# A change to a kernel

A Trainium2 kernel in raw Bass. Each change is traced through the code before it is run; then its result is given, and at the end why.

## The inputs

From the reference program:

~~~python
kernel_name = 'mk_decoder_postln_d1_seqx_r4_c6a8c0'
~~~

The reference program's inputs, by name, type and shape:

~~~text
x: float32 [16, 128, 256]
ctx_1024: float32 [16, 128, 256]
L0_attn_w_q: float32 [256, 1024]
L0_attn_w_k: float32 [256, 1024]
L0_attn_w_v: float32 [256, 1024]
L0_attn_w_o: float32 [1024, 256]
L0_xattn_Wq: float32 [256, 1024]
L0_xattn_Wk: float32 [256, 1024]
L0_xattn_Wv: float32 [256, 1024]
L0_xattn_Wo: float32 [1024, 256]
L0_ffn_router_kernel_DE: float32 [256, 8]
L0_ffn_kernel_gating_EDF: float32 [8, 256, 512]
L0_ffn_kernel_up_EDF: float32 [8, 256, 512]
L0_ffn_kernel_down_EFD: float32 [8, 512, 256]
~~~

## The kernel

This version passes the check below. Parts that the changes do not touch are left out, as marked.

~~~python
from contextlib import ExitStack
import concourse.bass as bass
from concourse import mybir
ALU = mybir.AluOpType
ACT = mybir.ActivationFunctionType
AX = mybir.AxisListType
F32 = mybir.dt.float32
F32R = mybir.dt.float32r
BF16 = mybir.dt.bfloat16
P = 128
HEADS = 16
DH = 64
# ... lines 13 to 18 left out
PAIR = 2
# ... lines 20 to 22 left out
RING = 4
# ... lines 24 to 26 left out
class Count:
    def __init__(self, before, first, per):
        self.before, self.first, self.per = before, first, per
    def at(self, it, n):
        if isinstance(it, int) and it == 0:
            return self.before + n
        return it * self.per + (self.before + self.first - self.per + n)
def schedule(cross, first, last):
    slots = [[("Q", 1), ("K", 1)],
# ... lines 36 to 42 left out
    if not first:
        slots[OUT_SLOT] += [("OUT", 0), ("OUT", 1)] if cross else [("OUT", None)]
    if not last:
        slots[5] += [("XT", 0)] + ([("XT", 1)] if cross else [])
    if last:
        slots[6] = []
    return slots
def banked(cross, slots):
    full = [j for s in schedule(cross, False, False) for j in s]
    return [[(j, full.index(j) % 2) for j in s] for s in slots]
def hi_ops(job):
    return {"K": 2, "OUT": 0}.get(job[0], 1)
def attention_stage(nc, ctx, tag, cross, x_dram, kv_dram, w_sb, mask, ident, ident16, psum, sb_of, y_drams, w_ready,
                    each_pass_sync=None, each_pass_vector=None):
    NIT = x_dram.shape[0] // PAIR
    D = x_dram.shape[2]
    KT = D // P
# ... lines 60 to 64 left out
    def sem(name):
        return ctx.enter_context(nc.semaphore(f"{tag}_{name}"))
    x_in, kv_in, res_in = sem("x_in"), sem("kv_in"), sem("res_in")
    job_mm, job_hi, job_free = sem("job_mm"), sem("job_hi"), sem("job_free")
    scores_ready, max_ready, exp_done = sem("scores_ready"), sem("max_ready"), sem("exp_done")
    recip_ready, probs_ready = sem("recip_ready"), sem("probs_ready")
    tr_done, pt_hi_done, pt_lo_done = sem("tr_done"), sem("pt_hi_done"), sem("pt_lo_done")
    pv_done, o_hi_done, o_lo_done = sem("pv_done"), sem("o_hi_done"), sem("o_lo_done")
    var_ready, stats_ready, moments_ready, rstd_ready, y_ready, y_stored = (
        sem("var_ready"), sem("stats_ready"), sem("moments_ready"), sem("rstd_ready"), sem("y_ready"), sem("y_stored"))
# ... lines 75 to 77 left out
    T = sb_of
    wq_hi, wq_lo, wk_hi, wk_lo, wv_hi, wv_lo, wo_hi, wo_lo = w_sb
    job_bank, S, PT, OT = psum
# ... lines 81 to 87 left out
    raw_in = [x_in, kv_in]
    def passes(emit, epilogue, eng):
        emit(0, True, False)
        with eng.Fori(1, NIT - 1) as it:
# ... lines 92 to 112 left out
        before = {}
# ... lines 114 to 118 left out
    def sync_program(sp):
        def xt_jobs(i, first):
            return C_job.at(i, [n for row in numbered(first, False) for n, j, _ in row if j[0] == "XT"][-1] + 1)
        def load_x(i):
            sp.dma_start(raw[0][:, :, :], x_pairs[i]).then_inc(x_in, 16)
            if cross:
                sp.dma_start(raw[1][:, :, :], kv_pairs[i]).then_inc(kv_in, 16)
        def store_y_load_res(i):
            sp.wait_ge(y_ready, i * PAIR)
            for y in y_pairs:
                sp.dma_start(y[i - 1], T["y_out"][:, :, :]).then_inc(y_stored, 16)
            sp.wait_ge(y_stored, i * STORED)
            sp.dma_start(T["x_res"][:, :, :], x_pairs[i]).then_inc(res_in, 16)
        def also(i):
            if each_pass_sync is not None:
                each_pass_sync(sp, i)
        load_x(0)
        sp.dma_start(T["x_res"][:, :, :], x_pairs[0]).then_inc(res_in, 16)
        sp.wait_ge(job_mm, len(PRE) - 2)
        load_x(1)
        sp.wait_ge(job_mm, xt_jobs(0, True))
# ... lines 140 to 143 left out
        with sp.Fori(2, NIT - 1) as i:
            sp.wait_ge(job_mm, xt_jobs(i - 1, False))
# ... lines 146 to 150 left out
        sp.wait_ge(y_ready, NIT * PAIR)
        for y in y_pairs:
            sp.dma_start(y[NIT - 1], T["y_out"][:, :, :]).then_inc(y_stored, 16)
        sp.wait_ge(y_stored, NIT * STORED)
    def tensor_program(pe):
        weight_of = {("Q", 0): 1, ("K", 0): 2, ("V", 0, 0): 3, [j for j in full if j[0] == "OUT"][0]: 4}
        def job_matmuls(job, bank, it, xt_of):
# ... lines 158 to 161 left out
            if kind == "XT":
                src, n = job[1], xt_of
                pe.wait_ge(raw_in[src], 16 * n + 16)
                for k in range(KT):
                    for b in range(PAIR):
                        mm = pe.transpose(ps[:, (k * PAIR + b) * P:(k * PAIR + b + 1) * P],
                                          raw[src][:, b, k * P:(k + 1) * P], ident[:, :])
                return mm
            if kind in "QK":
# ... lines 171 to 173 left out
                for c in range(CHUNKS):
                    cols = slice((g * CHUNKS + c) * P, (g * CHUNKS + c + 1) * P)
                    n = 0
                    for k in range(KT):
                        for w, t in terms(w_hi, w_lo, t_hi, t_lo):
                            mm = pe.matmul(ps[:, c * PAIR * P:(c + 1) * PAIR * P], w[:, k, cols], t[:, k, :],
                                           start=(n == 0), stop=(n == 3 * KT - 1))
                            n += 1
                return mm
            if kind == "V":
                _, b, half = job
                t_hi, t_lo = xT[1]
                n = 0
                for k in range(KT):
                    for t, w in terms(t_hi, t_lo, wv_hi, wv_lo):
                        mm = pe.matmul(ps[:, :], t[:, k, b * P:(b + 1) * P], w[:, k, half * 512:(half + 1) * 512],
                                       start=(n == 0), stop=(n == 3 * KT - 1))
                        n += 1
                return mm
            bs = range(PAIR) if job[1] is None else [job[1]]
            NC = GROUPS * CHUNKS
            for at, b in enumerate(bs):
                n = 0
                for c in range(NC):
                    for o, w in terms(T["oT_hi"], T["oT_lo"], wo_hi, wo_lo):
                        mm = pe.matmul(ps[:, at * D:(at + 1) * D], o[:, c, b, :], w[:, c, :],
                                       start=(n == 0), stop=(n == 3 * NC - 1))
                        n += 1
            return mm
        def qk(it, k):
# ... lines 204 to 207 left out
            if not (isinstance(it, int) and it == 0 and k < 2):
                pe.wait_ge(exp_done, C_unit.at(it, k - 1))
            for c in range(CHUNKS):
                out = S[k % 2][:, c * 2 * P:(c + 1) * 2 * P]
                n = 0
                for q, kk in terms(T["qT_hi"], T["qT_lo"], T["kT_hi"], T["kT_lo"]):
                    mm = pe.matmul(out, q[:, g % 2, c, b, :],
# ... lines 215 to 217 left out
                if not cross:
                    mm = pe.matmul(out, ident16[:, :], mask[:, :], start=False, stop=True)
            mm.then_inc(scores_ready, 1)
        def K_jobs(it):
            first, last = (isinstance(it, int) and it == 0), (isinstance(it, int) and it == NIT - 1)
            out = {0: C_job.at(it, 0)}
            for row in numbered(first, last):
                for n, j, _ in row:
# ... lines 226 to 228 left out
        def transposes(it, k):
            pe.wait_ge(probs_ready, C_unit.at(it, k + 1))
            if not (isinstance(it, int) and it == 0 and k < 2):
                pe.wait_ge(pt_lo_done, C_unit.at(it, k - 1))
            for h in range(UNIT_HEADS):
                mm = pe.transpose(PT[k % 2][:, h * P:(h + 1) * P], T["probs"][:, k % RING, h, :], ident[:, :])
            mm.then_inc(tr_done, 1)
        def pv(it, k):
            g, b = divmod(k % UNITS, PAIR)
            pe.wait_ge(pt_lo_done, C_unit.at(it, k + 1))
            if not (isinstance(it, int) and it == 0 and k < 2):
                pe.wait_ge(o_lo_done, C_unit.at(it, k - 1))
            if k in (0, 1, UNITS // 2, UNITS // 2 + 1):
                first, last = (isinstance(it, int) and it == 0), (isinstance(it, int) and it == NIT - 1)
                n = [n for row in numbered(first, last) for n, j, _ in row
                     if j == ("V", b, k // (UNITS // 2))][0]
                pe.wait_ge(job_free, C_job.at(it, n + 1))
            for c in range(CHUNKS):
                cols = slice((g * CHUNKS + c) * P, (g * CHUNKS + c + 1) * P)
                n = 0
                for v, p in terms(T["v_hi"], T["v_lo"], T["pT_hi"], T["pT_lo"]):
                    mm = pe.matmul(OT[k % 2][:, c * 2 * P:(c + 1) * 2 * P], v[:, b, cols],
# ... lines 251 to 253 left out
            mm.then_inc(pv_done, 1)
        def run_job(it, n, job, bank, before, pre_xt=None):
# ... lines 256 to 304 left out
    def job_dst(job):
# ... lines 306 to 311 left out
        if kind == "V":
            _, b, half = job
# ... lines 314 to 317 left out
    def scalar_program(act):
# ... lines 319 to 330 left out
        def exp(it, k):
            act.wait_ge(max_ready, C_unit.at(it, k + 1))
            if not (isinstance(it, int) and it == 0 and k < RING):
# ... lines 334 to 339 left out
        def pt_hi(it, k):
            act.wait_ge(tr_done, C_unit.at(it, k + 1))
            if not (isinstance(it, int) and it == 0 and k < 2):
# ... lines 343 to 375 left out
    def vector_program(dve):
# ... lines 377 to 387 left out
        def out_part(job, bank, jobs_done, pair):
            bs = list(range(PAIR)) if job[1] is None else [job[1]]
            dve.wait_ge(job_mm, jobs_done)
            dve.wait_ge(res_in, 16 * pair + 16)
            dve.tensor_tensor(T["y_sum"][:, bs[0]:bs[-1] + 1, :],
                              job_bank[bank][:, 0:len(bs) * D].rearrange("p (b d) -> p b d", d=D),
                              T["x_res"][:, bs[0]:bs[-1] + 1, :], ALU.add).then_inc(job_free, 1)
# ... lines 395 to 405 left out
        def neg_max(it, k):
            dve.wait_ge(scores_ready, C_unit.at(it, k + 1))
            dve.tensor_reduce(T["neg_max"][:, k % RING, :], S[k % 2][:, :].rearrange("p (h t) -> p h t", t=P),
                              AX.X, ALU.max, negate=True).then_inc(max_ready, 1)
        def recip(it, k):
            dve.wait_ge(exp_done, C_unit.at(it, k + 1))
            if not (isinstance(it, int) and it == 0 and k < RING):
# ... lines 413 to 462 left out
        def ln_count(it):
            first, last = False, (isinstance(it, int) and it == NIT - 1)
            n = [n for row in numbered(first, last) for n, j, _ in row if j[0] == "OUT"][-1]
# ... lines 466 to 484 left out
    def gpsimd_program(pool):
# ... lines 486 to 490 left out
        def rstd(pair):
            pool.wait_ge(moments_ready, pair * PAIR + PAIR)
            pool.tensor_tensor(T["var_eps"][:, :], T["mv"][:, :, 1], T["eps"][:, :], ALU.add).then_inc(var_ready, 1)
# ... lines 494 to 513 left out
def build(nc, args, out):
    (x, ctxt, a_wq, a_wk, a_wv, a_wo, c_wq, c_wk, c_wv, c_wo, router, w_gate, w_up, w_down) = args
    B, S, D = x.shape
    KT = D // P
    E = HEADS * DH
    NX, _, F = w_gate.shape
    FT = F // P
# ... lines 521 to 526 stand in the diff
    assert B // PAIR == NX and P == S
    x1 = nc.dram_tensor("x1_scratch", (B, S, D), F32).ap()
    x2 = nc.dram_tensor("x2_scratch", (TOK + P, D), F32).ap()
    acc = nc.dram_tensor("acc_scratch", (TOK + P, D), F32).ap()
    slots = nc.dram_tensor("slots_scratch", (TILES * P, META), F32).ap()
    with ExitStack() as ctx:
        def sb(name, shape, dt=F32, stack=ctx):
            return stack.enter_context(nc.sbuf_tensor(name, shape, dt))
        def sem(name):
            return ctx.enter_context(nc.semaphore(name))
        T = {}
        for n in ("x_raw", "c_raw", "x_res", "y_sum", "y_out"):
            T[n] = sb(n, [P, PAIR, D])
        T["neg_max"] = sb("neg_max", [P, RING, UNIT_HEADS])
        T["row_sum"] = sb("row_sum", [P, RING, UNIT_HEADS])
        T["row_inv"] = sb("row_inv", [P, RING, UNIT_HEADS])
        T["bn"] = sb("bn", [P, PAIR, 6])
        T["mv"] = sb("mv", [P, PAIR, 2])
        for n in ("rstd", "var_eps", "minus_half", "eps"):
            T[n] = sb(n, [P, PAIR])
        ident = sb("ident", [P, P])
        ident16 = sb("ident16", [P, P], BF16)
        mask = sb("mask", [P, 2 * P], BF16)
        absmax = sb("absmax", [P, NX, 2])
        def table(name, *shape, dt=F32, stack=ctx):
            return sb(name, [P, *shape], dt, stack)
        wr = table("router_w", KT, NX)
        e_of = table("e_of", NX)
        tie = table("tie", NX)
        below = table("below", NX, NX)
        edges = table("edges", NT)
        tile_no = table("tile_no", TILES)
        earlier = table("earlier", P, dt=BF16)
        ones16 = table("ones16", P, dt=BF16)
# ... lines 561 to 567 stand in the diff
        cmp8 = table("cmp8", NX, NX)
        slot_f = [table(f"slot_f{i}", NT) for i in range(2)]
# ... lines 570 to 576 stand in the diff
            "wmax", "wall", "w_exp", "w_inv", "w_scale", "act_inv"))
        fbn, fmv = table("fbn", 4, 6), table("fmv", 4, 2)
        fvar, frstd, f_half = table("fvar", 4), table("frstd", 4), table("f_half", 4)
        att = ExitStack()
        for n in ("xT", "cT"):
            for part in ("hi", "lo"):
                T[f"{n}_{part}"] = sb(f"{n}_{part}", [P, KT, PAIR * P], F32R, att)
        for part in ("hi", "lo"):
            T[f"qT_{part}"] = sb(f"qT_{part}", [P, 2, CHUNKS, PAIR, P], F32R, att)
            T[f"kT_{part}"] = sb(f"kT_{part}", [P, 2, CHUNKS, PAIR, 2, P], F32R, att)
            T[f"v_{part}"] = sb(f"v_{part}", [P, PAIR, E], F32R, att)
            T[f"pT_{part}"] = sb(f"pT_{part}", [P, 2, UNIT_HEADS, P], F32R, att)
            T[f"oT_{part}"] = sb(f"oT_{part}", [P, E // P, PAIR, P], F32R, att)
        T["probs"] = sb("probs", [P, RING, UNIT_HEADS, P], F32, att)
        raw_w = [sb(f"raw_{n}", [P, KT * E], F32, att) for n in WEIGHT_NAMES]
        w_sb = []
        for n, (a, b) in zip(WEIGHT_NAMES, [(KT, E)] * 3 + [(E // P, D)]):
            w_sb += [sb(f"{n}_hi", [P, a, b], F32R, att), sb(f"{n}_lo", [P, a, b], F32R, att)]
        scan_w = sb("scan_w", [P, 2, KT, F], F32, att)
        att.close()
# ... lines 597 to 604 stand in the diff
        lg, pr, sub, one1, one2, tmp8, tmp8b = (table(n, NT, NX, stack=late) for n in (
            "lg", "pr", "sub", "one1", "one2", "tmp8", "tmp8b"))
        both16 = table("both16", NT, NX, dt=BF16, stack=late)
        pad = [table(f"pad{i}", NT // 2 + NT, NX, stack=late) for i in range(2)]
# ... lines 609 to 622 stand in the diff
        w_in = [[sem(f"{tag}_{n}_in") for n in WEIGHT_NAMES] for tag in ("self", "cross")]
        w_hi_done, w_ready = sem("w_hi_done"), sem("w_ready")
        consts, zeroed, k_zeroed = sem("consts"), sem("zeroed"), sem("k_zeroed")
# ... lines 626 to 632 stand in the diff
        chain, exp1_in, exp1, exp2_in, exp2 = sem("chain"), sem("exp1_in"), sem("exp1"), sem("exp2_in"), sem("exp2")
        picked, ranks, slots_ready, plan_ready = sem("picked"), sem("ranks"), sem("slots_ready"), sem("plan_ready")
# ... lines 635 to 641 stand in the diff
        f_in, f_stats, f_mom, f_var, f_rstd, f_done, f_out = (
            sem("f_in"), sem("f_stats"), sem("f_mom"), sem("f_var"), sem("f_rstd"), sem("f_done"), sem("f_out"))
        def scan_load(sp, i):
            if not (isinstance(i, int) and i == 0):
                sp.wait_ge(scan_done, i)
            for n, w in enumerate((w_gate, w_up)):
                sp.dma_start(scan_w[:, n, :, :], w[i].rearrange("(k p) f -> p k f", p=P)).then_inc(scan_in, 16)
        def scan_max(dve, i):
            dve.wait_ge(scan_in, 32 * i + 32)
            dve.wait_ge(k_zeroed, 2)
            dve.tensor_reduce(absmax[:, i, :] if isinstance(i, int) else
                              absmax[:, bass.ds(i, 1), :].rearrange("p a b -> p (a b)"),
                              scan_w[:, :, :, :].rearrange("p n k f -> p n (k f)"), AX.X, ALU.max,
                              apply_absolute_value=True).then_inc(scan_done, 1)
        self_att = attention_stage(nc, ctx, "self", False, x, x, w_sb, mask, ident, ident16, psum, T, [x1],
                                   (w_ready, 0), scan_load, scan_max)
        cross_att = attention_stage(nc, ctx, "cross", True, x1, ctxt, w_sb, mask, ident, ident16, psum, T,
                                    [t[0:TOK, :].rearrange("(b p) d -> b p d", p=S) for t in (x2, acc)],
                                    (w_ready, 4))
        pe_end_self, pe_end_cross = self_att[5]["pe"], cross_att[5]["pe"]
        def load_weights(eng, ws, w_in):
            for n, w in enumerate(ws):
                k = KT if n < 3 else E // P
                eng.dma_start(raw_w[n][:, :].rearrange("p (k n) -> p k n", k=k),
# ... lines 666 to 673 left out
        def split_lo(dve, stage, n):
            dve.wait_ge(w_hi_done, stage * 4 + n + 1)
            dve.scalar_tensor_tensor(flat(w_sb[2 * n + 1]), raw_w[n][:, :], DH ** -0.5 if n == 0 else 1.0,
                                     flat(w_sb[2 * n]).bitcast(F32), ALU.mult, ALU.subtract).then_inc(w_ready, 1)
        def experts2(t, e):
            return t[:, e, :, :].rearrange("p k n -> p (k n)")
# ... lines 680 to 687 stand in the diff
            load_weights(sp, (a_wq, a_wk, a_wv, a_wo), w_in[0])
            sp.dma_start(wr[:, :, :], router.rearrange("(k p) e -> p k e", p=P)).then_inc(wr_in, 16)
            self_att[0](sp)
            cross_att[0](sp)
            sp.wait_ge(*pe_end_cross)
            sp.dma_start(rows2[:, :, :], x2[0:TOK, :].rearrange("(t p) d -> p t d", p=P)).then_inc(rows_in, 16)
            for e in range(NX):
                if e >= 2:
                    sp.wait_ge(raw_lo, 3 * (e - 1))
# ... lines 697 to 704 stand in the diff
            NC = NT // 4
            for c in range(NC + 1):
                if c < NC:
                    if c >= 2:
                        sp.wait_ge(f_done, 4 * (c - 1))
                    sp.dma_start(fin_in[c % 2][:, :, :], fin_src[c]).then_inc(f_in, 16)
                    sp.wait_ge(f_in, 16 * (c + 1))
                if c >= 1:
                    sp.wait_ge(f_done, 4 * c)
                    if c >= 2:
                        sp.wait_ge(f_out, 16 * (c - 1))
                    sp.dma_start(fin_dst[c - 1], fin_out[(c - 1) % 2][:, :, :]).then_inc(f_out, 16)
            sp.wait_ge(f_out, 16 * NC)
        @block.gpsimd
        def _(pool):
            pool.memset(ident[:, :], 0.0).then_inc(zeroed, 1)
# ... lines 721 to 723 left out
            for m in (ident, ident16):
# ... lines 725 to 748 left out
            for t, pattern, base, per_partition in (
                    (e_of[:, :], [[1, NX]], 0, 0), (tie[:, :], [[-1, NX]], NX, 0),
                    (edges[:, :], [[P, NT]], 0, 0), (tile_no[:, :], [[1, TILES]], 0, 0),
                    (unused[:, :, 1].bitcast(I32), [[0, TILES]], TOK, 1),
                    (meta[0][:, :, 1].bitcast(I32), [[P, NT]], 0, 1),
                    (meta[1][:, :, 1].bitcast(I32), [[P, NT]], 0, 1)):
                pool.iota(t, pattern, base=base, channel_multiplier=per_partition,
                          allow_small_or_imprecise_dtypes=True).then_inc(tables_pool, 1)
                n += 1
                pool.wait_ge(tables_pool, n)
            for t, v in ((below[:, :, :], 1.0), (earlier[:, :], 1.0), (ones16[:, :], 1.0), (zero_row[:, :], 0.0), (unused[:, :, 0], 0.0),
                         (f_half[:, :], -0.5)):
# ... lines 761 to 766 stand in the diff
                               pattern=[[1, P]], channel_multiplier=-1).then_inc(tables_pool, 1)
            n += 2
            pool.wait_ge(tables_pool, n)
            pool.dma_start(slots.rearrange("(j p) c -> p j c", p=P), unused[:, :, :]).then_inc(unused_out, 16)
            pool.dma_start(x2[TOK:TOK + P, :], zero_row[:, :]).then_inc(unused_out, 16)
            pool.dma_start(acc[TOK:TOK + P, :], zero_row[:, :]).then_inc(unused_out, 16)
# ... lines 773 to 775 left out
            pool.partition_all_reduce(wall[:, :], wmax[:, :], P, bass.bass_isa.ReduceOp.max).then_inc(max_all, 1)
            cross_att[4](pool)
            pool.wait_ge(unused_out, 48)
            for which in range(2):
                pool.wait_ge(slots_ready, which + 1)
                for t in range(NT):
                    pool.indirect_dma_start(out=slots, out_offset=bass.IndirectOffsetOnAxis(
# ... lines 783 to 804 stand in the diff
                pool.wait_ge(y_sb, j + 1)
# ... lines 806 to 823 stand in the diff
        @block.scalar
        def _(act):
            split_hi(act, 0)
            self_att[2](act)
            act.wait_ge(*pe_end_self)
            split_hi(act, 1)
            cross_att[2](act)
            act.wait_ge(*pe_end_cross)
            for c in range(NCH):
                for k in range(KT):
                    act.wait_ge(x2T_mm, c * KT + k + 1)
                    if c >= 2 and k == 0:
                        act.wait_ge(log_mm, c - 1)
                    act.activation(x2T[c % 2][:, k, :], psum[0][k][:, :], ACT.Copy).then_inc(x2T_sb, 1)
            act.wait_ge(exp1_in, 1)
            act.activation(pr[:, :, :], sub[:, :, :], ACT.Exp).then_inc(exp1, 1)
# ... lines 840 to 886 stand in the diff
                dve.memset(T[f"kT_{part}"][:, :, :, :, :, :].rearrange("p a c b h t -> p (a c b h t)").bitcast(F32),
                           0.0).then_inc(k_zeroed, 1)
            dve.wait_ge(k_zeroed, 2)
            for n in range(4):
                split_lo(dve, 0, n)
            self_att[3](dve)
# ... lines 893 to 895 left out
            def link(ins):
                done[0] += 1
                ins.then_inc(chain, 1)
                dve.wait_ge(chain, done[0])
            dve.wait_ge(scan_done, NX)
            dve.tensor_reduce(wmax[:, :], absmax[:, :, :].rearrange("p e n -> p n e"), AX.X, ALU.max)\
# ... lines 902 to 904 left out
            link(dve.tensor_single_scalar(w_inv[:, :].bitcast(I32), w_exp[:, :].bitcast(I32), 0x7F800000,
# ... lines 906 to 922 left out
            link(dve.tensor_reduce(col[:, :], lg[:, :, :], AX.X, ALU.max))
            TTs(sub[:, :, :], lg[:, :, :], over(col[:, :]), ALU.subtract).then_inc(exp1_in, 1)
            dve.wait_ge(exp1, 1)
            link(dve.tensor_reduce(col[:, :], pr[:, :, :], AX.X, ALU.add))
            link(dve.reciprocal(col2[:, :], col[:, :]))
            link(TTs(lg[:, :, :], pr[:, :, :], over(col2[:, :]), ALU.mult))
            def pick(probs, top, one):
                link(dve.tensor_reduce(top, probs, AX.X, ALU.max))
                link(TTs(tmp8[:, :, :], probs, over(top), ALU.is_equal))
                link(TTs(tmp8b[:, :, :], tmp8[:, :, :], under(tie[:, :], NT), ALU.mult))
                link(dve.tensor_reduce(col2[:, :], tmp8b[:, :, :], AX.X, ALU.max))
                link(TTs(one, tmp8b[:, :, :], over(col2[:, :]), ALU.is_equal))
            pick(lg[:, :, :], p1[:, :], one1[:, :, :])
            link(dve.scalar_tensor_tensor(sub[:, :, :], one1[:, :, :], -2.0, lg[:, :, :], ALU.mult, ALU.add))
            pick(sub[:, :, :], p2[:, :], one2[:, :, :])
            TTs(both16[:, :, :], one1[:, :, :], one2[:, :, :], ALU.add).then_inc(picked, 1)
            TTs(col[:, :], p2[:, :], p1[:, :], ALU.subtract).then_inc(exp2_in, 1)
            dve.wait_ge(exp2, 1)
            link(dve.tensor_scalar(col2[:, :], wt2[:, :], 1.0, None, ALU.add))
# ... lines 942 to 953 left out
            step = 1
            while step < NT:
                link(TTs(pad[1 - src][:, H:H + NT, :], pad[src][:, H:H + NT, :], pad[src][:, H - step:H + NT - step, :],
                         ALU.add))
                src, step = 1 - src, 2 * step
            total = pad[src][:, H + NT - 1, :]
            link(dve.tensor_copy(ntok[:, :], total))
# ... lines 961 to 967 stand in the diff
            link(TTs(tmp8[:, :, :], tmp8b[:, :, :], under(end_e[:, :], NT), ALU.add))
            for which, one in enumerate((one1, one2)):
                link(TTs(tmp8b[:, :, :], tmp8[:, :, :], one[:, :, :], ALU.mult))
                link(dve.tensor_reduce(slot_f[which][:, :], tmp8b[:, :, :], AX.X, ALU.add))
                dve.tensor_copy(slot_i[which][:, :], slot_f[which][:, :]).then_inc(slots_ready, 1)
            link(TTs(cum1[:, :], cum0[:, :], tiles_e[:, :], ALU.add))
            link(TTs(mine[:, :, :], over(tile_no[:, :]), under(cum0[:, :], TILES), ALU.is_ge))
            link(TTs(mine2[:, :, :], over(tile_no[:, :]), under(cum1[:, :], TILES), ALU.is_ge))
            link(TTs(mine[:, :, :], mine[:, :, :], mine2[:, :, :], ALU.subtract))
            link(TTs(mine2[:, :, :], mine[:, :, :], under(e_of[:, :], TILES), ALU.mult))
            link(dve.tensor_reduce(expert_f[:, :], mine2[:, :, :], AX.X, ALU.add))
            dve.tensor_copy(expert_i[:, :], expert_f[:, :]).then_inc(plan_ready, 1)
            def expert_lo(e):
                for n, w in enumerate((wg, wu)):
                    dve.wait_ge(raw_hi, 3 * e + n + 1)
                    dve.scalar_tensor_tensor(experts2(w[1], e), raw_x[e % 2][n][:, :], w_scale[:, n:n + 1],
                                             experts2(w[0], e), ALU.mult, ALU.subtract).then_inc(raw_lo, 1)
# ... lines 985 to 994 stand in the diff
                                         ALU.mult, ALU.subtract).then_inc(xt_lo, 1)
            def hidden(j, s):
                dve.wait_ge(u_mm, j + 1)
                dve.wait_ge(silu_done, j + 1)
                dve.scalar_tensor_tensor(hid[s][:, :], u_ps[s][:, :], act_inv[:, 1:2], gated[:, :],
                                         ALU.mult, ALU.mult).then_inc(hid_done, 1)
            def turn_h(j):
# ... lines 1002 to 1045 stand in the diff
                for t in range(4):
                    dve.bn_stats(fbn[:, t, :], src[:, t, :]).then_inc(f_stats, 1)
                dve.wait_ge(f_stats, 4 * (c + 1))
                for t in range(4):
                    dve.bn_aggr(fmv[:, t, :], fbn[:, t, :]).then_inc(f_mom, 1)
                dve.wait_ge(f_mom, 4 * (c + 1))
                dve.tensor_scalar(fvar[:, :], fmv[:, :, 1], EPS, None, ALU.add).then_inc(f_var, 1)
# ... lines 1053 to 1055 left out
                for t in range(4):
                    dve.tensor_scalar(fin_out[c % 2][:, t, :], src[:, t, :], fmv[:, t, 0:1], frstd[:, t:t + 1],
                                      ALU.subtract, ALU.mult).then_inc(f_done, 1)
        @block.tensor
        def _(pe):
            def router_chunk(c):
                pe.wait_ge(x2T_sb, (c + 1) * KT)
                if c:
                    pe.wait_ge(log_sb, c)
                for k in range(KT):
                    mm = pe.matmul(psum[3][0][0:NX, :], wr[:, k, :], x2T[c % 2][:, k, :], start=(k == 0),
                                   stop=(k == KT - 1))
                mm.then_inc(log_mm, 1)
# ... lines 1069 to 1074 left out
            for c in range(NCH):
                for k in range(KT):
                    if c:
                        pe.wait_ge(x2T_sb, (c - 1) * KT + k + 1)
                    for t in range(CT):
                        mm = pe.transpose(psum[0][k][:, t * P:(t + 1) * P], rows2[:, c * CT + t, k * P:(k + 1) * P],
                                          ident[:, :])
                    mm.then_inc(x2T_mm, 1)
                if c:
                    router_chunk(c - 1)
            router_chunk(NCH - 1)
            pe.wait_ge(log_sb, NCH)
            for t in range(NT):
                mm = pe.transpose(psum[3][1][:, t * NX:(t + 1) * NX], logT[:, t * P:(t + 1) * P], ident[0:NX, 0:NX])
            mm.then_inc(logits_mm, 1)
            pe.wait_ge(picked, 1)
# ... lines 1091 to 1110 stand in the diff
                    for k in range(KT):
                        for xx, ww in terms(xt16[s][0], xt16[s][1], w[0], w[1]):
                            mm = pe.matmul(ps[:, :], xx[:, k, :], ww[:, bass.ds(e, 1), k, :].rearrange("p a f -> p (a f)"),
# ... lines 1114 to 1129 stand in the diff
                    for hh, ww in terms(hidT[0], hidT[1], wd[0], wd[1]):
                        mm = pe.matmul(y_ps[:, 0:D], hh[:, k, :], ww[:, bass.ds(e, 1), k, :].rearrange("p a d -> p (a d)"),
# ... lines 1132 to 1159 stand in the diff
_OUTS = [((16, 128, 256), "float32")]
def kernel(**inputs):
    import numpy as _np
    import concourse.bacc as _bacc
    from concourse import mybir as _mybir
    from concourse.bass_utils import run_bass_kernel_spmd as _run
    nc = _bacc.Bacc("TRN2", target_bir_lowering=False, num_devices=1)
# ... lines 1167 to 1179 left out
~~~

## The check

Each version is built for the chip and then run in the instruction-level simulator with its race detector on. The run must end, and the outputs must be finite and agree with the reference within bounds. A version can fail by a data race, a semaphore race, a deadlock, NaN or inf, wrong values, a read of memory that it has not written, or a refusal by the build. The simulator fills memory that was never written with NaN and refuses most reads of bytes that still belong to an earlier tile. The race detector takes semaphore waits and drains, with what follows from them, as order. Queue order serves between TensorE's matmuls and transposes, except in the row-tile case below; on another engine it does not order a compute instruction's write after an earlier compute instruction's read, whatever the distance. It also counts as data races, when nothing orders them, two engines on one PSUM bank and 32-partition quadrant, reads included; two matmuls from different row tiles of one tiling mode into one bank and quadrant; and two Pool instructions in which different Q7 cores both read or both write the same 16 partitions, the cores being counted from each operand's start partition. A wait on an engine's compute instruction covers its earlier compute instructions. Most reads of SBUF or PSUM bytes last written under another tensor's name are refused, padding included.

## Change 1, to the kernel above

~~~diff
--- before.py
+++ after.py
@@ -521,6 +521,7 @@
     TOK = B * S
     NT = TOK // P
     TILES = (2 * TOK) // P + NX - 1
+    AHEAD = 4
     META = 2
     H16 = mybir.dt.float16
     I32 = mybir.dt.int32
@@ -561,7 +562,7 @@
         zero_row = table("zero_row", D)
         unused = table("unused_slots", TILES, META)
         meta = [table(f"meta{i}", NT, META) for i in range(2)]
-        slot = table("slot_meta", TILES, META)
+        slot = table("slot_meta", TILES + 1, META)
         col, col2, p1, p2, wt1, wt2 = (table(n, NT) for n in ("col", "col2", "p1", "p2", "wt1", "wt2"))
         ntok, tiles_e, cum0, cum1, end_e = (table(n, NX) for n in ("ntok", "tiles_e", "cum0", "cum1", "end_e"))
         cmp16 = table("cmp16", NX, NT)
@@ -570,7 +571,7 @@
         slot_i = [table(f"slot_i{i}", NT, dt=I32) for i in range(2)]
         expert_f = table("expert_f", TILES)
         expert_i = table("expert_i", TILES, dt=I32)
-        get_tok = [table(f"get_tok{i}", 1, dt=I32) for i in range(2)]
+        get_tok = [table(f"get_tok{i}", 1, dt=I32) for i in range(AHEAD)]
         put_tok = [table(f"put_tok{i}", 1, dt=I32) for i in range(2)]
         row_w = [table(f"row_w{i}", 1) for i in range(2)]
         wmax, wall, w_exp, w_inv, w_scale, act_inv = (table(n, 2) for n in (
@@ -597,8 +598,8 @@
         wg = [sb(f"wg_{part}", [P, NX, KT, F], H16) for part in ("hi", "lo")]
         wu = [sb(f"wu_{part}", [P, NX, KT, F], H16) for part in ("hi", "lo")]
         wd = [sb(f"wd_{part}", [P, NX, FT, D], F32R) for part in ("hi", "lo")]
+        raw_x = [[sb(f"raw_expert{i}_{n}", [P, KT * F]) for n in ("gate", "up", "down")] for i in range(2)]
         late = ExitStack()
-        raw_x = [[sb(f"raw_expert{i}_{n}", [P, KT * F], F32, late) for n in ("gate", "up", "down")] for i in range(2)]
         rows2 = sb("rows2", [P, NT, D], F32, late)
         x2T = [sb(f"x2T{i}", [P, KT, 512], F32, late) for i in range(2)]
         logT = sb("logits_T", [NX, TOK], F32, late)
@@ -609,14 +610,13 @@
         mine, mine2 = (t[:, :, :].rearrange("p k t -> p (k t)")[:, 0:TILES * NX].rearrange("p (j e) -> p j e", e=NX)
                        for t in x2T)
         late.close()
-        xrow = [sb(f"xrow{i}", [P, D]) for i in range(2)]
+        xrow = [sb(f"xrow{i}", [P, D]) for i in range(AHEAD)]
         xt16 = [[sb(f"xt16_{part}{i}", [P, KT, P], H16) for part in ("hi", "lo")] for i in range(2)]
         gated = sb("gated", [P, F])
         hid = [sb(f"hidden{i}", [P, F]) for i in range(2)]
         hidT = [sb(f"hiddenT_{part}", [P, FT, P], F32R) for part in ("hi", "lo")]
         yrow = [sb(f"yrow{i}", [P, D]) for i in range(2)]
-        fin_in = [sb(f"fin_in{i}", [P, 4, D]) for i in range(2)]
-        fin_out = [sb(f"fin_out{i}", [P, 4, D]) for i in range(2)]
+        fin_in, fin_out = ([raw_x[i][n][:, :].rearrange("p (t d) -> p t d", d=D) for i in range(2)] for n in range(2))
         psum = [[ctx.enter_context(nc.psum_tensor(f"{n}{i}", [P, 512], F32)) for i in range(2)]
                 for n in ("job", "scores", "probsT", "outT")]
         xt_ps, g_ps, u_ps, (ht_ps, y_ps) = psum
@@ -626,7 +626,7 @@
         tables, tables_pool = sem("tables"), sem("tables_pool")
         scan_in, scan_done, max_all, scale_ready = sem("scan_in"), sem("scan_done"), sem("max_all"), sem("scale_ready")
         wr_in, rows_in = sem("wr_in"), sem("rows_in")
-        raw_in = sem("raw_in")
+        raw_in = [sem("raw_in_even"), sem("raw_in_odd")]
         raw_hi, raw_lo = sem("raw_hi"), sem("raw_lo")
         x2T_mm, x2T_sb, log_mm, log_sb, logits_mm = (
             sem("x2T_mm"), sem("x2T_sb"), sem("log_mm"), sem("log_sb"), sem("logits_mm"))
@@ -635,7 +635,7 @@
         unused_out, dispatched, slots_in = sem("unused_out"), sem("dispatched"), sem("slots_in")
         get_ready, put_ready, w_kept, pool_step = sem("get_ready"), sem("put_ready"), sem("w_kept"), sem("pool_step")
         xt_mm, xt_hi, xt_lo = sem("xt_mm"), sem("xt_hi"), sem("xt_lo")
-        x_gathered = [sem("x_gathered_even"), sem("x_gathered_odd")]
+        x_gathered = [sem(f"x_gathered{i}") for i in range(AHEAD)]
         g_mm, u_mm, silu_done, hid_done, ht_mm, ht_hi, ht_lo = (
             sem("g_mm"), sem("u_mm"), sem("silu_done"), sem("hid_done"), sem("ht_mm"), sem("ht_hi"), sem("ht_lo"))
         y_mm, y_sb, y_added = sem("y_mm"), sem("y_sb"), sem("y_added")
@@ -680,8 +680,24 @@
         TOK_CHUNK = 512
         NCH = TOK // TOK_CHUNK
         CT = TOK_CHUNK // P
-        LOOP = (TILES - 3) // 2
-        assert TILES % 2 == 1
+        SPLIT_FIRST = 3
+        LOOP = TILES // AHEAD
+        def expert_steps(eng, step):
+            for j in range(AHEAD):
+                step(j, j)
+            with eng.Fori(1, LOOP) as m:
+                for c in range(AHEAD):
+                    step(m * AHEAD + c, c)
+            for j in range(LOOP * AHEAD, TILES):
+                step(j, j % AHEAD)
+        def within(j):
+            return not isinstance(j, int) or j < TILES
+        def splits_at(j):
+            if not isinstance(j, int) or j >= AHEAD:
+                return []
+            e = SPLIT_FIRST + j
+            return list(range(e, NX)) if j == AHEAD - 1 else [e]
+        assert LOOP * AHEAD + 1 < TILES
         block = ctx.enter_context(nc.Block())
         @block.sync
         def _(sp):
@@ -697,8 +713,7 @@
                 for n, w in enumerate((w_gate, w_up, w_down)):
                     k = KT if n < 2 else FT
                     sp.dma_start(raw_x[e % 2][n][:, :].rearrange("p (k f) -> p k f", k=k),
-                                 w[e].rearrange("(k p) f -> p k f", p=P)).then_inc(raw_in, 16)
-                sp.wait_ge(raw_in, 48 * (e + 1))
+                                 w[e].rearrange("(k p) f -> p k f", p=P)).then_inc(raw_in[e % 2], 16)
             sp.wait_ge(y_added, 16 * TILES)
             fin_src = acc[0:TOK, :].rearrange("(c t p) d -> c p t d", p=P, t=4)
             fin_dst = out.rearrange("b p d -> (b p) d").rearrange("(c t p) d -> c p t d", p=P, t=4)
@@ -761,6 +776,8 @@
                 pool.memset(t, v).then_inc(tables_pool, 1)
                 n += 1
                 pool.wait_ge(tables_pool, n)
+            pool.tensor_copy(slot[:, TILES:TILES + 1, :], unused[:, 0:1, :]).then_inc(tables_pool, 1)
+            n += 1
             pool.affine_select(out=below[:, :, :], in_=below[:, :, :], compare_op=ALU.is_gt, fill=0.0, base=0,
                                pattern=[[1, NX], [-1, NX]], channel_multiplier=0).then_inc(tables_pool, 1)
             pool.affine_select(out=earlier[:, :], in_=earlier[:, :], compare_op=ALU.is_gt, fill=0.0, base=0,
@@ -783,22 +800,21 @@
                         ap=slot_i[which][:, t:t + 1], axis=0), in_=meta[which][:, t, :], in_offset=None)\
                         .then_inc(dispatched, 16)
             pool.wait_ge(dispatched, 32 * NT)
-            pool.dma_start(slot[:, :, :], slots.rearrange("(j p) c -> p j c", p=P)).then_inc(slots_in, 16)
+            pool.dma_start(slot[:, 0:TILES, :], slots.rearrange("(j p) c -> p j c", p=P)).then_inc(slots_in, 16)
             pool.wait_ge(slots_in, 16)
-            pool.wait_ge(raw_lo, 3 * NX)
             def step():
                 pool.sem_inc(pool_step, 1)
-            def gather(j, s, first):
-                if not first:
-                    pool.wait_ge(xt_mm, j - 1)
-                pool.tensor_copy(get_tok[s][:, :], slot[:, bass.ds(j, 1), 1].bitcast(I32)).then_inc(get_ready, 1)
+            def gather(j, c):
+                pool.tensor_copy(get_tok[c][:, :], slot[:, bass.ds(j, 1), 1].bitcast(I32)).then_inc(get_ready, 1)
+                if not isinstance(j, int) or j >= AHEAD:
+                    pool.wait_ge(xt_mm, j - AHEAD + 1)
                 pool.wait_ge(get_ready, j + 1)
                 step()
-                pool.indirect_dma_start(out=xrow[s][:, :], out_offset=None, in_=x2,
-                                        in_offset=bass.IndirectOffsetOnAxis(ap=get_tok[s][:, :], axis=0))\
-                    .then_inc(x_gathered[s], 16)
-            def add_rows(j, s, first):
-                if not first:
+                pool.indirect_dma_start(out=xrow[c][:, :], out_offset=None, in_=x2,
+                                        in_offset=bass.IndirectOffsetOnAxis(ap=get_tok[c][:, :], axis=0))\
+                    .then_inc(x_gathered[c], 16)
+            def add_rows(j, s):
+                if not isinstance(j, int) or j >= 1:
                     pool.wait_ge(y_added, 16 * j)
                 pool.tensor_copy(put_tok[s][:, :], slot[:, bass.ds(j, 1), 1].bitcast(I32)).then_inc(put_ready, 1)
                 pool.wait_ge(put_ready, j + 1)
@@ -806,18 +822,13 @@
                 step()
                 pool.indirect_dma_start(out=acc, out_offset=bass.IndirectOffsetOnAxis(ap=put_tok[s][:, :], axis=0),
                                         in_=yrow[s][:, :], in_offset=None, compute_op=ALU.add).then_inc(y_added, 16)
-            gather(0, 0, True)
-            gather(1, 1, True)
-            gather(2, 0, False)
-            add_rows(0, 0, True)
-            with pool.Fori(0, LOOP) as m:
-                j = m * 2 + 1
-                gather(j + 2, 1, False)
-                add_rows(j, 1, False)
-                gather(j + 3, 0, False)
-                add_rows(j + 1, 0, False)
-            add_rows(TILES - 2, 1, False)
-            add_rows(TILES - 1, 0, False)
+            for c in range(AHEAD):
+                gather(c, c)
+            def expert_step(j, c):
+                if within(j + AHEAD if isinstance(j, int) else j):
+                    gather(j + AHEAD, c)
+                add_rows(j, c % 2)
+            expert_steps(pool, expert_step)
             for c in range(NT // 4):
                 pool.wait_ge(f_var, c + 1)
                 pool.tensor_tensor(frstd[:, :], fvar[:, :], f_half[:, :], ALU.pow).then_inc(f_rstd, 1)
@@ -840,47 +851,43 @@
             act.wait_ge(exp2_in, 1)
             act.activation(wt2[:, :], col[:, :], ACT.Exp).then_inc(exp2, 1)
             act.wait_ge(scale_ready, 1)
-            for e in range(NX):
-                act.wait_ge(raw_in, 48 * (e + 1))
+            def expert_hi(e):
+                act.wait_ge(raw_in[e % 2], 48 * (e // 2 + 1))
                 for n, w in enumerate((wg, wu)):
                     act.activation(experts2(w[0], e), raw_x[e % 2][n][:, :], ACT.Copy,
                                    scale=w_scale[:, n:n + 1]).then_inc(raw_hi, 1)
                 act.activation(experts2(wd[0], e), raw_x[e % 2][2][:, :], ACT.Copy).then_inc(raw_hi, 1)
-            act.wait_ge(raw_lo, 3 * NX)
-            def turn_x(j, s, first):
+            def turn_x(j, s):
                 act.wait_ge(xt_mm, j + 1)
-                if not first:
+                if not isinstance(j, int) or j >= 2:
                     act.wait_ge(u_mm, j - 1)
                 act.activation(xt16[s][0][:, :, :].rearrange("p k t -> p (k t)"), xt_ps[s][:, 0:KT * P], ACT.Copy,
                                scale=X_SCALE).then_inc(xt_hi, 1)
-            def silu(j, s, first):
+            def silu(j, s):
                 act.wait_ge(g_mm, j + 1)
-                if not first:
+                if not isinstance(j, int) or j >= 1:
                     act.wait_ge(hid_done, j)
                 act.activation(gated[:, :], g_ps[s][:, :], ACT.Silu, scale=act_inv[:, 0:1]).then_inc(silu_done, 1)
-            def turn_h(j, first):
+            def turn_h(j):
                 act.wait_ge(ht_mm, j + 1)
-                if not first:
+                if not isinstance(j, int) or j >= 1:
                     act.wait_ge(y_mm, j)
                 act.activation(hidT[0][:, :, :].rearrange("p k t -> p (k t)"), ht_ps[:, :], ACT.Copy)\
                     .then_inc(ht_hi, 1)
-            turn_x(0, 0, True)
-            turn_x(1, 1, True)
-            silu(0, 0, True)
-            turn_h(0, True)
-            silu(1, 1, False)
-            turn_x(2, 0, False)
-            with act.Fori(0, LOOP) as m:
-                j = m * 2 + 1
-                turn_h(j, False)
-                silu(j + 1, 0, False)
-                turn_x(j + 2, 1, False)
-                turn_h(j + 1, False)
-                silu(j + 2, 1, False)
-                turn_x(j + 3, 0, False)
-            turn_h(TILES - 2, False)
-            silu(TILES - 1, 0, False)
-            turn_h(TILES - 1, False)
+            for e in range(SPLIT_FIRST):
+                expert_hi(e)
+            turn_x(0, 0)
+            turn_x(1, 1)
+            silu(0, 0)
+            def expert_step(j, c):
+                for e in splits_at(j):
+                    expert_hi(e)
+                turn_h(j)
+                if within(j + 1):
+                    silu(j + 1, (c + 1) % 2)
+                if within(j + 2):
+                    turn_x(j + 2, c % 2)
+            expert_steps(act, expert_step)
         @block.vector
         def _(dve):
             for part in ("hi", "lo"):
@@ -961,7 +968,8 @@
             link(TTs(tmp8[:, :, :], pad[src][:, H:H + NT, :], tot_ps, ALU.subtract))
             link(TTs(tmp8b[:, :, :], tmp8[:, :, :], before_ps, ALU.add))
             link(TTs(cmp16[:, :, :], over(ntok[:, :], NT), under(edges[:, :], NX), ALU.is_gt))
-            link(dve.tensor_reduce(tiles_e[:, :], cmp16[:, :, :], AX.X, ALU.add))
+            link(dve.tensor_reduce(cum1[:, :], cmp16[:, :, :], AX.X, ALU.add))
+            link(dve.tensor_scalar(tiles_e[:, :], cum1[:, :], 1.0, None, ALU.max))
             link(TTs(cmp8[:, :, :], below[:, :, :], under(tiles_e[:, :], NX), ALU.mult))
             link(dve.tensor_reduce(cum0[:, :], cmp8[:, :, :], AX.X, ALU.add))
             link(dve.tensor_scalar(end_e[:, :], cum0[:, :], float(P), None, ALU.mult))
@@ -985,10 +993,7 @@
                 dve.wait_ge(raw_hi, 3 * e + 3)
                 TTs(experts2(wd[1], e), raw_x[e % 2][2][:, :], experts2(wd[0], e).bitcast(F32),
                     ALU.subtract).then_inc(raw_lo, 1)
-            for e in range(NX):
-                expert_lo(e)
-            dve.wait_ge(slots_in, 16)
-            def turn_x(j, s, first):
+            def turn_x(j, s):
                 dve.wait_ge(xt_hi, j + 1)
                 dve.scalar_tensor_tensor(xt16[s][1][:, :, :].rearrange("p k t -> p (k t)"), xt_ps[s][:, 0:KT * P],
                                          X_SCALE, xt16[s][0][:, :, :].rearrange("p k t -> p (k t)"),
@@ -1002,44 +1007,29 @@
                 dve.wait_ge(ht_hi, j + 1)
                 TTs(hidT[1][:, :, :].rearrange("p k t -> p (k t)"), ht_ps[:, :],
                     hidT[0][:, :, :].rearrange("p k t -> p (k t)").bitcast(F32), ALU.subtract).then_inc(ht_lo, 1)
-            def weigh(j, s, first):
-                dve.wait_ge(slots_in, 16)
+            def weigh(j, s):
                 dve.tensor_copy(row_w[s][:, :], slot[:, bass.ds(j, 1), 0]).then_inc(w_kept, 1)
-                if not first:
+                if not isinstance(j, int) or j >= 2:
                     dve.wait_ge(y_added, 16 * (j - 1))
                 dve.wait_ge(y_mm, j + 1)
                 dve.wait_ge(w_kept, j + 1)
                 dve.tensor_scalar(yrow[s][:, :], y_ps[:, 0:D], row_w[s][:, :], None, ALU.mult).then_inc(y_sb, 1)
-            turn_x(0, 0, True)
-            turn_x(1, 1, True)
+            for e in range(SPLIT_FIRST):
+                expert_lo(e)
+            dve.wait_ge(slots_in, 16)
+            turn_x(0, 0)
+            turn_x(1, 1)
             hidden(0, 0)
-            turn_h(0)
-            hidden(1, 1)
-            turn_x(2, 0, False)
-            weigh(0, 0, True)
-            turn_h(1)
-            hidden(2, 0)
-            turn_x(3, 1, False)
-            weigh(1, 1, True)
-            turn_h(2)
-            hidden(3, 1)
-            turn_x(4, 0, False)
-            weigh(2, 0, False)
-            with dve.Fori(1, LOOP) as m:
-                j = m * 2 + 1
+            def expert_step(j, c):
+                for e in splits_at(j):
+                    expert_lo(e)
                 turn_h(j)
-                hidden(j + 1, 0)
-                turn_x(j + 2, 1, False)
-                weigh(j, 1, False)
-                turn_h(j + 1)
-                hidden(j + 2, 1)
-                turn_x(j + 3, 0, False)
-                weigh(j + 1, 0, False)
-            turn_h(TILES - 2)
-            hidden(TILES - 1, 0)
-            weigh(TILES - 2, 1, False)
-            turn_h(TILES - 1)
-            weigh(TILES - 1, 0, False)
+                if within(j + 1):
+                    hidden(j + 1, (c + 1) % 2)
+                if within(j + 2):
+                    turn_x(j + 2, c % 2)
+                weigh(j, c % 2)
+            expert_steps(dve, expert_step)
             for c in range(NT // 4):
                 src = fin_in[c % 2]
                 dve.wait_ge(f_in, 16 * (c + 1))
@@ -1091,20 +1081,17 @@
             m = both16[:, :, :].rearrange("p t e -> p (t e)")
             pe.matmul(psum[2][0][:, 0:NT * NX], earlier[:, :], m, start=True, stop=True)
             pe.matmul(psum[2][1][:, 0:NT * NX], ones16[:, :], m, start=True, stop=True).then_inc(ranks, 1)
-            pe.wait_ge(raw_lo, 3 * NX)
             pe.wait_ge(plan_ready, 1)
-            def turn_x(j, s, first):
-                if isinstance(j, int):
-                    pe.wait_ge(x_gathered[s], 16 * ((j - s) // 2 + 1))
-                else:
-                    pe.wait_ge(x_gathered[s], (j - s) * 8 + 16)
-                if not first:
+            def turn_x(j, c):
+                pe.wait_ge(x_gathered[c], (j - c) * (16 // AHEAD) + 16)
+                if not isinstance(j, int) or j >= 2:
                     pe.wait_ge(xt_lo, j - 1)
                 for k in range(KT):
-                    mm = pe.transpose(xt_ps[s][:, k * P:(k + 1) * P], xrow[s][:, k * P:(k + 1) * P], ident[:, :])
+                    mm = pe.transpose(xt_ps[c % 2][:, k * P:(k + 1) * P], xrow[c][:, k * P:(k + 1) * P], ident[:, :])
                 mm.then_inc(xt_mm, 1)
             def gate_up(j, s):
                 e = pe.value_load(expert_i[0:1, bass.ds(j, 1)], min_val=0, max_val=NX - 1)
+                pe.wait_ge(raw_lo, e * 3 + 3)
                 pe.wait_ge(xt_lo, j + 1)
                 for ps, w, done in ((g_ps[s], wg, g_mm), (u_ps[s], wu, u_mm)):
                     n = 0
@@ -1114,16 +1101,15 @@
                                            start=(n == 0), stop=(n == 3 * KT - 1))
                             n += 1
                     mm.then_inc(done, 1)
-                return e
             def turn_h(j, s):
                 pe.wait_ge(hid_done, j + 1)
                 for k in range(FT):
                     mm = pe.transpose(ht_ps[:, k * P:(k + 1) * P], hid[s][:, k * P:(k + 1) * P], ident[:, :])
                 mm.then_inc(ht_mm, 1)
-            def down(j, first):
+            def down(j):
                 e = pe.value_load(expert_i[0:1, bass.ds(j, 1)], min_val=0, max_val=NX - 1)
                 pe.wait_ge(ht_lo, j + 1)
-                if not first:
+                if not isinstance(j, int) or j >= 1:
                     pe.wait_ge(y_sb, j)
                 n = 0
                 for k in range(FT):
@@ -1132,28 +1118,17 @@
                                        start=(n == 0), stop=(n == 3 * FT - 1))
                         n += 1
                 mm.then_inc(y_mm, 1)
-            turn_x(0, 0, True)
-            turn_x(1, 1, True)
+            turn_x(0, 0)
+            turn_x(1, 1)
             gate_up(0, 0)
-            turn_h(0, 0)
-            gate_up(1, 1)
-            turn_x(2, 0, False)
-            down(0, True)
-            with pe.Fori(0, LOOP) as m:
-                j = m * 2 + 1
-                turn_h(j, 1)
-                gate_up(j + 1, 0)
-                turn_x(j + 2, 1, False)
-                down(j, False)
-                turn_h(j + 1, 0)
-                gate_up(j + 2, 1)
-                turn_x(j + 3, 0, False)
-                down(j + 1, False)
-            turn_h(TILES - 2, 1)
-            gate_up(TILES - 1, 0)
-            down(TILES - 2, False)
-            turn_h(TILES - 1, 0)
-            down(TILES - 1, False)
+            def expert_step(j, c):
+                turn_h(j, c % 2)
+                if within(j + 1):
+                    gate_up(j + 1, (c + 1) % 2)
+                if within(j + 2):
+                    turn_x(j + 2, (c + 2) % AHEAD)
+                down(j)
+            expert_steps(pe, expert_step)
 _INS = ["x", "ctx_1024", "L0_attn_w_q", "L0_attn_w_k", "L0_attn_w_v", "L0_attn_w_o", "L0_xattn_Wq", "L0_xattn_Wk",
         "L0_xattn_Wv", "L0_xattn_Wo", "L0_ffn_router_kernel_DE", "L0_ffn_kernel_gating_EDF", "L0_ffn_kernel_up_EDF",
         "L0_ffn_kernel_down_EFD"]
~~~

### Trace

1. Hunks in order.
   - AHEAD = 4 is added, and `slot` grows from 39 to 40 entries.
   - `get_tok` and `xrow` go from 2 to 4 buffers.
   - `raw_x` leaves the `late` stack. `fin_in` and `fin_out` become views of `raw_x`.
   - `raw_in` splits into even and odd. `x_gathered` becomes four semaphores.
   - `expert_steps`, `within` and `splits_at` are added.
   - SP loses its `raw_in` wait. Pool copies into `slot[:, TILES]`, loses its `raw_lo` wait, and has a rewritten `gather` and schedule.
   - ACT and DVE split experts 3 to 7 inside steps 0 to 3. `tiles_e` is forced to at least 1, through `cum1`.
   - PE waits `raw_lo` per expert, and its schedule is rewritten.

2. Sizes. TOK = 2048, NT = 16, NX = 8, TILES = 39, KT = 2, and LOOP = 9. The `(t d)` view with t = 4 needs 1024 floats, so F = 512. `Fori(1, NIT - 1)` leaves pass NIT-1 to an epilogue, so the end is exclusive. Steps are 0..3, then m = 1..8 giving 4..35, then 36..38. Every tile is stepped once.

3. Space. The late-phase peak held `raw_x` before and holds it now. The weights take 131072, `raw_x` 24576, `rows2` 16384, `x2T` 8192, `logT` 8192, seven small tables 3584, `both16` 256 and the pads 1536, which makes 193792. The always-live tensors come to about 17036, near 17650 when padded to 32 bytes. The total is about 211442 against about 212800. The growth of at most 72 bytes is already in it, so it fits.

4. Do the new overlays collide now that Pool no longer waits for `raw_lo`? `xrow`, `xt16`, `gated`, `hid` and `hidT` fill 16 KiB, all over `rows2`. The PE transposes that read `rows2` precede `logits_mm`, which feeds the DVE chain and then `slots_ready`. `yrow` lies over `x2T[0]`, where `mine` lives, but DVE writes `yrow` after the linked chain. The overlay is ordered.

5. `raw_x` loads. Expert 2 is issued after `raw_lo` reaches 3 and expert 3 after 6. Each parity semaphore therefore carries one expert at a time, and `48 * (e // 2 + 1)` has one meaning. `fin_in` is loaded after `y_added` reaches 624, which follows `y_sb` on DVE and thus all 24 `raw_lo` increments. `fin_out` writes follow `f_in`, hence the same chain, so the reuse holds.

6. Can the deferred splits deadlock? With at least one tile per expert, tile j has expert at most j, and padding tiles yield expert 0. The tile sum is at most 32 + (m - 1) + (8 - m) = 39. Experts 0..2 are split ahead, 3, 4 and 5 at steps 0, 1 and 2, and 6 and 7 at step 3. SP needs `raw_lo` 12 for expert 5 (expert 3, step 0), 15 for expert 6 (step 1) and 18 for expert 7 (step 2). `gate_up(3)` in PE step 2 needs expert 3, which is available. No cycle appears. `cum1` as scratch is linked on both sides before its later use.

7. The extra gather. In the loop j = 35 gives `gather(39, 3)`. It reads `slot[:, 39]`, written from `unused[:, 0:1, :]` after the waited iotas and memsets. Its tokens are 2048+p, in bounds of the 2176 rows. It waits for `xt_mm` 36, so `xrow[3]` is free. PE's last wait on `x_gathered[3]` is (35-3)*4+16 = 144, met by nine gathers before the tenth can start. The count of `tables_pool` grows to 16. Waits elsewhere may be in left-out lines, but Pool itself waits n before the all-reduce that DVE's scale work takes.

8. Buffers across steps. `xt_ps` is guarded by `xt_lo >= j-1`. `g_ps` and `u_ps` are covered because DVE's `turn_x(j)` follows `hidden(j-1)`. `hid[s]` is free because `u_mm` j+1 follows PE `turn_h(j-1)`. `hidT` waits `y_mm >= j`. For `row_w[s]`, DVE's `turn_h(j)` follows PE `down(j-1)`, which waited `y_sb >= j-1`, so the scale at j-2 has finished. All of these are closed.

9. `gather` itself. The old text waited `xt_mm` before rewriting `get_tok`. The new text runs `pool.tensor_copy(get_tok[c][:, :], ...)` first and only then `pool.wait_ge(xt_mm, j - AHEAD + 1)`. What orders the copy after the DMA of gather(j-4), which takes its offsets from `get_tok[c]`?
   - Middle trip, j = 8 in step 4: `add_rows(3)` came before and waited for `y_sb` 4. That follows `down(3)`, which on PE follows `turn_x(5)`, hence `turn_x(4)` with its `x_gathered[0]` wait. Ordered.
   - j = 5, step 1: `add_rows(0)` waited for `y_sb` 1, thus `down(0)`, thus `turn_x(2)` and `turn_x(1)`. Ordered.
   - j = 4, step 0: before it stand only gathers 0 to 3. Their waits are `get_ready` 1, 2, 3 and 4, and all are met by Pool's own copies. Nothing has waited on `x_gathered[0]` or `xt_mm`. The copy into `get_tok[0]` can meet the offset read of gather 0.

10. Does a `get_ready` wait help there? It covers Pool's copies and earlier Pool instructions. The indirect transfer is a DMA, and its completion is its own semaphore. The Trainium skill's DMA page states that the completion semaphore is the ordering a kernel author has. It also says Q7 cores generate the descriptors, so the index read could count as Pool work that the later wait covers. That is the one way out. `add_rows` keeps its `y_added` wait before the `put_tok` copy, the safe order.

11. PE waits `raw_lo` for `e * 3 + 3`, with e a loaded value in 0..7. DVE's third increment per expert also covers `wd` and, through `raw_hi`, the ACT halves. `down(j)` follows `gate_up(j)`, so its weights are covered.

12. Weighing. Space, tile plan, splits, overlays and the extra gather all close. The one open place is the first rewrite of `get_tok[0]` at gather 4 against gather 0's offset read, with `xt_mm >= 1` waited only afterwards. The forecast is a data race there, with a pass as the alternative if the offset read belongs to Pool's instruction.

Verdict before the run: it fails with a data race (chance of passing: 40 in 100).

### Result

The version failed with a data race.

~~~text
RaceCondition: Single-core race (core 0)
WRITE(get_tok0) without proper synchronization with prior op READ(get_tok0) that updates x_gathered0 to 16, but this WRITE only waited on x_gathered0 >= 0.
Prior Instruction I-727 :  PL DMACopy out=[dt.float32@xrow0_set:[[256, 128], [1, 256]]] in=[dt.float32@x2_scratch_set:[[256, 2176], [1, 256]], dt.int32@get_tok0_set:[[1, 128], [1, 1]], R[Pool_last_index_725]] queue=qPoolDynamic mode=Copy oob_is_err=True cce_op=AluOpType.bypass single_packet=False ant_dge_precooked=False  update:S[x_gathered0]+=16
Current Instruction I-746 :  PL TensorCopy out=[dt.int32@get_tok0_set:[[1, 128], [1, 1]]] in=[dt.int32@slot_meta_set+9:[[80, 128], [2, 1]]]  update:S[get_ready]++1
~~~

## Trying a fix

Step 9 found this fault. I-727 is the indirect DMA of gather(0, 0), whose offsets come from `get_tok0`; I-746 is the copy of gather(4, 0), ordered after `x_gathered0 >= 0` only. The `xt_mm` wait, 1 for j = 4, has to stand before that copy.

~~~diff
--- before.py
+++ after.py
@@ -806,7 +806,7 @@
                 pool.sem_inc(pool_step, 1)
             def gather(j, c):
-                pool.tensor_copy(get_tok[c][:, :], slot[:, bass.ds(j, 1), 1].bitcast(I32)).then_inc(get_ready, 1)
                 if not isinstance(j, int) or j >= AHEAD:
                     pool.wait_ge(xt_mm, j - AHEAD + 1)
+                pool.tensor_copy(get_tok[c][:, :], slot[:, bass.ds(j, 1), 1].bitcast(I32)).then_inc(get_ready, 1)
                 pool.wait_ge(get_ready, j + 1)
                 step()
~~~

PE's `turn_x(0, 0)` waits for `x_gathered[0]` to reach 16 before it raises `xt_mm` to 1, so the moved wait orders the copy after the transfer and its offset read. The same holds for every later j. No count or size changes, and the wait already preceded the gather's DMA, so no new deadlock arises. What remains is a second fault hidden behind this one, in the deferred splits or the overlays. Chance of passing: 80 in 100.

The patched version passed the check.

The run confirms that the moved wait satisfies the checker and that no further fault hid behind it in the simulator; the patched version was not run on a chip. The patch cures the race by a real order, since PE raises `xt_mm` after its wait on the gather's completion. It gives up the chance to run the index copy ahead of that wait. The four buffers and the deferred splits stay.

## Why change 1 failed

The deciding rule is that the offset read of an indirect DMA ends, for an engine's instruction that rewrites the offsets, at the DMA's completion semaphore or at something ordered after it. It comes from the message and agrees with the Trainium skill's DMA page, which makes that semaphore the author's ordering.

Before the change `gather` waited for `xt_mm` at j - 1 ahead of the copy, from j = 2 on, which follows the completion of gather j - 2 on the same buffer.

Harm on a chip is unclear: Q7 cores generate the descriptors, and gather 0's offsets may be consumed before three further gathers have been issued (not run).

The trace in hindsight. Step 9 decided it: it singled out j = 4 against gather 0, the reported pair. Its later cases recount correctly: `add_rows(0)` orders j = 5, and `add_rows(3)` orders j = 8. Step 10 left open whether the offset read counts as Pool work covered by a later wait. The message settles this for the checker, but not for the chip. The pass of the patched version supports the closures of space, splits, overlays and the tenth gather in the simulator, though no run tested them alone. Step 7 left open whether left-out lines hold other `tables_pool` waits.

To carry over. When gathers are issued several ahead, check in the first steps that each rewrite of an offset buffer comes after a wait that follows the completion of the DMA that read it. A later step's waits on other work can hide the gap.
